# A change to a kernel

A Trainium2 kernel in Tile for eight cores. Each change is traced through the code before it is run; then its result is given, and at the end why.

## The inputs

From the reference program:

~~~python
kernel_name = 'mk_adaln_d1_jaxref_r8_658952'
_drawn_inputs = setup_float32
def setup_float32(seed: int=0):
    np.random.seed(seed)
    _w = jnp.asarray
    def _L0_attn_setup():
        import jax, jax.numpy as jnp
        import numpy as np
        D = 128
        key = jax.random.key(0)
        k0, k1, k2, k3 = jax.random.split(key, 4)
        x = jax.random.normal(k0, (4, 256, D), dtype=jnp.float32)
        Wk = jax.random.normal(k1, (D, D), dtype=jnp.float32) * 0.02
        Wq = jax.random.normal(k2, (D, D), dtype=jnp.float32) * 0.02
        Wv = jax.random.normal(k3, (D, D), dtype=jnp.float32) * 0.02
        return {'x': x, 'Wk': Wk, 'Wq': Wq, 'Wv': Wv}
    _L0_attn_in = _L0_attn_setup()
    def _L0_ffn_setup():
        import jax, jax.numpy as jnp
        import numpy as np
        B, S, H, E, K = (2, 128, 128, 8, 2)
        F = 4 * H
        key = jax.random.key(0)
        ks = jax.random.split(key, 8)
        std = 0.02
        return {'x': jax.random.normal(ks[0], (B, S, H), jnp.float32), 'gate_w': jax.random.normal(ks[1], (E, H), jnp.float32) * (std / np.sqrt(H)), 'gate_bias': jnp.zeros((E,), jnp.float32), 'Wu': jax.random.normal(ks[2], (E, F, H), jnp.float32) * std, 'bu': jnp.zeros((E, F), jnp.float32), 'Wd': jax.random.normal(ks[3], (E, H, F), jnp.float32) * std, 'bd': jnp.zeros((E, H), jnp.float32), 'sWu': jax.random.normal(ks[4], (F, H), jnp.float32) * std, 'sbu': jnp.zeros((F,), jnp.float32), 'sWd': jax.random.normal(ks[5], (H, F), jnp.float32) * std, 'sbd': jnp.zeros((H,), jnp.float32)}
    _L0_ffn_in = _L0_ffn_setup()
    _L0_c = _w((lambda *s: np.random.randn(*s).astype(np.float32) * 0.05)(2, 128))
    _L0_wmod = _w((lambda *s: np.random.randn(*s).astype(np.float32) * 0.05)(128, 6 * 128) * 128 ** (-0.5))
    _d = {'L0_attn_x': _L0_attn_in['x'], 'L0_attn_Wk': _L0_attn_in['Wk'], 'L0_attn_Wq': _L0_attn_in['Wq'], 'L0_attn_Wv': _L0_attn_in['Wv'], 'L0_ffn_gate_w': _L0_ffn_in['gate_w'], 'L0_ffn_gate_bias': _L0_ffn_in['gate_bias'], 'L0_ffn_Wu': _L0_ffn_in['Wu'], 'L0_ffn_bu': _L0_ffn_in['bu'], 'L0_ffn_Wd': _L0_ffn_in['Wd'], 'L0_ffn_bd': _L0_ffn_in['bd'], 'L0_ffn_sWu': _L0_ffn_in['sWu'], 'L0_ffn_sbu': _L0_ffn_in['sbu'], 'L0_ffn_sWd': _L0_ffn_in['sWd'], 'L0_ffn_sbd': _L0_ffn_in['sbd'], 'L0_c': _L0_c, 'L0_wmod': _L0_wmod}
    _x0 = _d['L0_attn_x']
    _d['L0_attn_x'] = jax.random.normal(jax.random.fold_in(jax.random.key(0), 1), (2, 2048, 128), dtype=_x0.dtype)
    del _x0
    return _d
def setup_float32(seed=0):
    import zlib
    import numpy as np
    out = dict(_drawn_inputs(seed))
    spreads = {'L0_ffn_gate_bias': (0.0, 0.352),
     'L0_ffn_bu': (0.0, 0.8),
     'L0_ffn_bd': (0.0, 0.467),
     'L0_ffn_sbu': (0.0, 0.8),
     'L0_ffn_sbd': (0.0, 2.0)}
    factors = {'L0_attn_Wk': 8.0,
     'L0_attn_Wq': 8.0,
     'L0_attn_Wv': 8.0,
     'L0_ffn_gate_w': 5.202,
     'L0_ffn_Wu': 6.016,
     'L0_ffn_Wd': 5.437,
     'L0_ffn_sWu': 8.0,
     'L0_ffn_sWd': 8.0,
     'L0_c': 2.695,
     'L0_wmod': 2.765}
    for name, (base, spread) in spreads.items():
        noise = np.random.default_rng([zlib.crc32(name.encode()), seed]).standard_normal(out[name].shape)
        drawn = base * np.exp(spread * noise) if base else spread * noise
        out[name] = jnp.asarray(drawn.astype(out[name].dtype))
    for name, factor in factors.items():
        out[name] = (out[name] * factor).astype(out[name].dtype)
    return out
def setup_inputs():
    return {k: jnp.asarray(v).astype(jnp.bfloat16) for k, v in setup_float32(0).items()}
~~~

## The kernel

This version passes the check below.

~~~python
import numpy as np
import ml_dtypes
import concourse.bass as bass
from concourse import mybir
from concourse.libnrt import PhysicalAddress, get_dma_mask_from_physical, logical_to_physical_core_id
from contextlib import ExitStack
BF = mybir.dt.bfloat16
F32 = mybir.dt.float32
I32 = mybir.dt.int32
ALU = mybir.AluOpType
ACTF = mybir.ActivationFunctionType
AX = mybir.AxisListType
NEG = -1e30
def input_shard_spec():
    eight = ("core_a", "core_b", "hbm")
    return {
        "L0_attn_x": ("core_a", None, None),
        "L0_c": ("core_a", None),
        "L0_ffn_Wu": (eight, None, None),
        "L0_ffn_Wd": (eight, None, None),
    }
def _mask_table():
    def tok(i):
        return 256 * (i // 2) + 2 * np.arange(128) + (i % 2)
    t = np.zeros((4, 2, 128, 4, 128), np.float32)
    for j in range(4):
        q = tok(j)
        for i in range(4):
            bad = tok(i)[:, None] > q[None, :]
            t[j, 0, :, i, :] = np.where(bad, NEG, 0.0)
            t[j, 1, :, i, :] = np.where(bad.T, NEG, 0.0)
    return t.reshape(4, 2, 128, 512).astype(ml_dtypes.bfloat16)
def kernel(tc, ins, outs):
    nc = tc.nc
    x = ins["L0_attn_x"][0]
    out = outs[0]
    G8 = [list(range(8))]
    masks = nc.inline_tensor(_mask_table(), name="mask_table")
    with ExitStack() as es:
        cp = es.enter_context(tc.tile_pool(name="cp", bufs=1))
        wp = es.enter_context(tc.tile_pool(name="wp", bufs=3))
        psA = es.enter_context(tc.psum_pool(name="psA", bufs=3))
        psB = es.enter_context(tc.psum_pool(name="psB", bufs=3))
        psO = es.enter_context(tc.psum_pool(name="psO", bufs=2))
        ET = mybir.EngineType
        ALL = {ET.PE, ET.Activation, ET.DVE, ET.Pool, ET.SP}
        manual = ExitStack()
        manual.enter_context(tc.manual_schedule(engines=ALL))
        ident = cp.tile([128, 128], BF, name="ident")
        nc.gpsimd.memset(ident[:], 0.0)
        nc.gpsimd.affine_select(
            out=ident[:], in_=ident[:], compare_op=ALU.not_equal, fill=1.0, base=0,
            pattern=[[-1, 128]], channel_multiplier=1,
        )
        epsT = cp.tile([128, 1], F32, name="epsT")
        nc.gpsimd.memset(epsT[:], 1e-5)
        identP = cp.tile([128, 128], BF, name="identP")
        nc.gpsimd.tensor_scalar(identP[:], ident[:], -1.0 / 128.0, None, ALU.add)
        cT = cp.tile([128, 1], BF, name="cT")
        xg = [cp.tile([128, 4, 128], BF, name=f"xg{g}") for g in range(4)]
        wmod = cp.tile([128, 768], BF, name="wmod")
        wqkv = cp.tile([128, 3, 128], BF, name="wqkv")
        def load_x(eng, g):
            eng.dma_start(
                out=xg[g][:].rearrange("p (b u) d -> p b u d", u=2),
                in_=x[512 * g : 512 * (g + 1), :].rearrange("(b p u) d -> p b u d", p=128, u=2),
            )
        nc.scalar.preload_act_table_set("natural_log_exp_and_others")
        nc.scalar.dma_start(out=cT[:], in_=ins["L0_c"].rearrange("o d -> d o"))
        nc.scalar.dma_start(out=wmod[:, 0:256], in_=ins["L0_wmod"][:, 0:256])
        nc.scalar.dma_start(out=wqkv[:, 0], in_=ins["L0_attn_Wq"][:, :])
        pid = nc.sync.partition_id()
        jp = pid % 4
        xqb = cp.tile([128, 4, 128], BF, name="xqb")
        nc.sync.dma_start(
            out=xqb[:],
            in_=x[:, :].rearrange("(s b p u) d -> b u p s d", s=4, b=2, u=2)[bass.ds(jp // 2, 1), bass.ds(jp % 2, 1)].rearrange(
                "b u p s d -> (b u p) s d"
            ),
        )
        nc.sync.dma_start(out=wqkv[:, 1], in_=ins["L0_attn_Wk"][:, :])
        load_x(nc.sync, 0)
        nc.sync.dma_start(out=wmod[:, 256:768], in_=ins["L0_wmod"][:, 256:768])
        load_x(nc.sync, 1)
        mk = cp.tile([128, 512], BF, name="mk")
        nc.sync.dma_start(out=mk[:], in_=masks[bass.ds(jp, 1), 0, :, :].rearrange("o p f -> (o p) f"))
        load_x(nc.sync, 2)
        load_x(nc.sync, 3)
        swun = cp.tile([128, 4, 128], BF, name="swun")
        nc.sync.dma_start(out=swun[:], in_=ins["L0_ffn_sWu"][:, :].rearrange("(n p) d -> p n d", p=128))
        swdn = cp.tile([128, 512], BF, name="swdn")
        nc.sync.dma_start(out=swdn[:], in_=ins["L0_ffn_sWd"][:, :])
        mk7 = cp.tile([128, 7, 512], BF, name="mk7")
        nc.sync.dma_start(out=mk7[:, 3], in_=masks[bass.ds(jp, 1), 1, :, :].rearrange("o p f -> (o p) f"))
        nc.gpsimd.dma_start(out=wqkv[:, 2], in_=ins["L0_attn_Wv"][:, :])
        wun = cp.tile([128, 4, 128], BF, name="wun")
        nc.gpsimd.dma_start(out=wun[:], in_=ins["L0_ffn_Wu"][0].rearrange("(n p) d -> p n d", p=128))
        wdn = cp.tile([128, 512], BF, name="wdn")
        nc.gpsimd.dma_start(out=wdn[:], in_=ins["L0_ffn_Wd"][0])
        misc = cp.tile([44, 128], BF, name="misc")
        nc.gpsimd.dma_start(out=misc[0:32, :], in_=ins["L0_ffn_bu"][:, :].rearrange("e (n p) -> (e n) p", p=128))
        nc.gpsimd.dma_start(out=misc[32:36, :], in_=ins["L0_ffn_sbu"][:].rearrange("(n p) -> n p", p=128))
        nc.gpsimd.dma_start(out=misc[36:44, :], in_=ins["L0_ffn_gate_w"][:, :])
        bd9 = cp.tile([9, 128], BF, name="bd9")
        nc.gpsimd.dma_start(out=bd9[0:8, :], in_=ins["L0_ffn_bd"][:, :])
        nc.gpsimd.dma_start(out=bd9[8:9, :], in_=ins["L0_ffn_sbd"][:].unsqueeze(0))
        gbias = cp.tile([128, 8], BF, name="gbias")
        nc.gpsimd.dma_start(out=gbias[:], in_=ins["L0_ffn_gate_bias"][:].unsqueeze(0).to_broadcast([128, 8]))
        ident32 = cp.tile([128, 128], F32, name="ident32")
        nc.gpsimd.tensor_copy(ident32[:], ident[:])
        wt = cp.tile([128, 4, 9], F32, name="wt")
        nc.gpsimd.memset(wt[:, :, 8:9], 0.1)
        def stats(src, pairs, name):
            t = cp.tile([128, pairs, 6], F32, name=f"st_{name}")
            for b in range(pairs):
                nc.vector.bn_stats(t[:, b], src(b).rearrange("p u d -> p d u"))
            return t
        def rstd(t, pairs, name):
            r = cp.tile([128, pairs, 2], F32, name=f"rs_{name}")
            nc.scalar.activation(r[:], t[:, :, 2::3], ACTF.Ln, scale=1.0 / 128.0, bias=epsT[:])
            nc.scalar.activation(r[:], r[:], ACTF.Exp, scale=-0.5)
            return r
        def normalise(eng, dst, src, st, rs, i):
            b, u = divmod(i, 2)
            eng.tensor_scalar(dst, src, st[:, b, 1 + 3 * u : 2 + 3 * u], rs[:, b, u : u + 1], ALU.subtract, ALU.mult)
        wz = cp.tile([128, 512], BF, name="wz")
        nc.vector.memset(wz[:], 0.0)
        pwarm = [psA.tile([128, 512], F32, name="pwarm", tag="a")]
        def warm(n, w=128):
            for _ in range(n):
                nc.tensor.matmul(pwarm[0][:, 0:w], lhsT=wz[:, 0:128], rhs=wz[:, 0:w], start=True, stop=True)
        xT = [cp.tile([128, 512], BF, name=f"xT{g}") for g in range(4)]
        V = [cp.tile([128, 4, 129], BF, name=f"V{g}") for g in range(4)]
        for g in range(4):
            nc.vector.memset(V[g][:, :, 128:129], 1.0)
        st = [None] * 4
        rs = [None] * 4
        def kstats(g):
            st[g] = stats(lambda b: xg[g][:, 2 * b : 2 * b + 2, :], 2, f"k{g}")
        def tr4(src):
            pz = psB.tile([128, 512], BF, name="pz", tag="b")
            for i in range(4):
                nc.tensor.transpose(pz[:, i * 128 : (i + 1) * 128], src[:, i], ident[:])
            return pz
        def trw(up, dn, pool=psB, tag="b"):
            pt = pool.tile([128, 1024], BF, name="pt", tag=tag)
            for n in range(4):
                nc.tensor.transpose(pt[:, n * 128 : (n + 1) * 128], up[:, n, :], ident[:])
            for n in range(4):
                nc.tensor.transpose(pt[:, 512 + n * 128 : 512 + (n + 1) * 128], dn[:, n * 128 : (n + 1) * 128], ident[:])
            return pt
        ee = cp.tile([128, 3], F32, name="ee")
        warm(7, 512)
        nc.scalar.activation(ee[:, 0:1], cT[:], ACTF.Exp, scale=-1.0)
        nc.vector.tensor_scalar(ee[:, 1:2], ee[:, 0:1], 1.0, None, ALU.add)
        nc.vector.reciprocal(ee[:, 2:3], ee[:, 1:2])
        sc = cp.tile([128, 1], BF, name="sc")
        nc.vector.tensor_tensor(sc[:], ee[:, 2:3], cT[:], ALU.mult)
        sc2 = cp.tile([128, 128], BF, name="sc2")
        nc.vector.tensor_scalar(sc2[:], sc[:].to_broadcast([128, 128]), 2.0, None, ALU.mult)
        pc = psB.tile([128, 8], F32, name="pc", tag="b")
        for n, idx in enumerate((1, 0)):
            nc.tensor.matmul(pc[:, n : n + 1], lhsT=wmod[:, idx * 128 : (idx + 1) * 128], rhs=sc[:], start=True, stop=True)
        mods = cp.tile([128, 4], F32, name="mods")
        nc.vector.tensor_scalar(mods[:, 0:1], pc[:, 0:1], 1.0, None, ALU.add)
        nc.vector.tensor_copy(mods[:, 1:2], pc[:, 1:2])
        stq = stats(lambda b: xqb[:, 2 * b : 2 * b + 2, :], 2, "q")
        warm(3, 512)
        TP = cp.tile([128, 128], BF, name="TP")
        nc.vector.tensor_scalar(TP[:], identP[:], mods[:, 0:1], None, ALU.mult)
        sab = cp.tile([128, 128], BF, name="sab")
        nc.vector.tensor_copy(sab[:], mods[:, 1:2].to_broadcast([128, 128]))
        rsq = rstd(stq, 2, "q")
        pw = psB.tile([128, 512], F32, name="pw", tag="b")
        nc.tensor.matmul(pw[:, 0:128], lhsT=wqkv[:, 0], rhs=TP[:], start=True, stop=True)
        nc.tensor.matmul(pw[:, 128:256], lhsT=wqkv[:, 1], rhs=TP[:], start=True, stop=True)
        nc.tensor.matmul(pw[:, 256:257], lhsT=wqkv[:, 0], rhs=sab[:, 0:1], start=True, stop=True)
        AA = cp.tile([128, 257], BF, name="AA")
        nc.scalar.copy(AA[:], pw[:, 0:257])
        gab = cp.tile([128, 256], F32, name="gab")
        gsg = cp.tile([128, 256], F32, name="gsg")
        ga2 = cp.tile([128, 256], F32, name="ga2")
        pzx0 = psA.tile([128, 512], BF, name="pzx0", tag="a")
        for i in range(4):
            nc.tensor.transpose(pzx0[:, i * 128 : (i + 1) * 128], xg[0][:, i], ident[:])
        pM = psB.tile([128, 132], F32, name="pM", tag="b")
        nc.tensor.matmul(pM[:, 0:128], lhsT=AA[:, 0:128], rhs=AA[:, 128:256], start=True, stop=True)
        nc.tensor.matmul(pM[:, 128:129], lhsT=AA[:, 128:256], rhs=AA[:, 256:257], start=True, stop=True)
        M = cp.tile([128, 128], BF, name="M")
        m0 = cp.tile([128, 1], F32, name="m0")
        zq = cp.tile([128, 4, 128], BF, name="zq")
        for i in range(4):
            r = rsq[:, i // 2, i % 2 : i % 2 + 1]
            nc.vector.tensor_scalar(zq[:, i], xqb[:, i], r, None, ALU.mult)
        nc.scalar.copy(xT[0][:], pzx0[:])
        nc.scalar.mul(M[:], pM[:, 0:128], 1.0 / np.sqrt(128.0))
        nc.scalar.mul(m0[:], pM[:, 128:129], 1.0 / np.sqrt(128.0))
        pzq = []
        for h in range(2):
            pz = psB.tile([128, 256], BF, name="pzq", tag="b")
            for k in range(2):
                nc.tensor.transpose(pz[:, k * 128 : (k + 1) * 128], zq[:, 2 * h + k], ident[:])
            pzq.append(pz)
        ptm = trw(wun, wdn, psO, "o")
        mine = cp.tile([128, 1024], BF, name="mine")
        zqT = cp.tile([128, 512], BF, name="zqT")
        nc.vector.tensor_copy(zqT[:, 0:256], pzq[0][:])
        nc.scalar.copy(zqT[:, 256:512], pzq[1][:])
        kstats(0)
        G = cp.tile([128, 512], BF, name="G")
        pG = [psA.tile([128, 256], F32, name="pG0", tag="a"), psB.tile([128, 256], F32, name="pG1", tag="b")]
        for h in range(2):
            nc.tensor.matmul(pG[h][:], lhsT=M[:], rhs=zqT[:, 256 * h : 256 * (h + 1)], start=True, stop=True)
        nc.vector.tensor_scalar(G[:, 0:256], pG[0][:], m0[:], None, ALU.add)
        nc.scalar.activation(G[:, 256:512], pG[1][:], ACTF.Identity, bias=m0[:])
        pg = psO.tile([128, 264], F32, name="pg", tag="o")
        nc.tensor.matmul(pg[:, 0:128], lhsT=sc2[:], rhs=wmod[:, 256:384], start=True, stop=True)
        nc.tensor.matmul(pg[:, 128:256], lhsT=sc2[:], rhs=wmod[:, 640:768], start=True, stop=True)
        for n, idx in ((256, 3), (257, 4)):
            nc.tensor.matmul(pg[:, n : n + 1], lhsT=wmod[:, idx * 128 : (idx + 1) * 128], rhs=sc[:], start=True, stop=True)
        pwv = psB.tile([128, 256], F32, name="pwv", tag="b")
        nc.tensor.matmul(pwv[:, 0:128], lhsT=TP[:], rhs=wqkv[:, 2], start=True, stop=True)
        nc.tensor.matmul(pwv[:, 128:256], lhsT=sab[:], rhs=wqkv[:, 2], start=True, stop=True)
        warm(1, 512)
        pgs = cp.tile([128, 256], F32, name="pgs")
        nc.vector.tensor_copy(pgs[:], pg[:, 0:256])
        rs[0] = rstd(st[0], 2, "k0")
        mT = cp.tile([128, 44], F32, name="mT")
        nc.vector.scalar_tensor_tensor(ga2[:, 0:128], pgs[:, 0:128], -1.0, pgs[:, 0:128], ALU.mult, ALU.max)
        nc.vector.tensor_scalar(gsg[:, 0:128], pgs[:, 0:128], 0.0, 0.5, ALU.is_ge, ALU.subtract)
        kstats(1)
        nc.vector.scalar_tensor_tensor(gab[:, 0:128], ga2[:, 0:128], 0.5, gsg[:, 0:128], ALU.max, ALU.mult)
        nc.vector.tensor_scalar(mods[:, 3:4], pg[:, 257:258], 1.0, None, ALU.add)
        nc.vector.tensor_copy(mods[:, 2:3], pg[:, 256:257])
        gbB = cp.tile([128, 128], BF, name="gbB")
        WV = cp.tile([128, 128], BF, name="WV")
        nc.vector.tensor_tensor(WV[:], pwv[:, 0:128], gab[:, 0:128], ALU.mult)
        cst = cp.tile([128, 128], F32, name="cst")
        nc.vector.tensor_tensor(cst[:], pwv[:, 128:256], gab[:, 0:128], ALU.mult)
        every = cp.tile([128, 8, 1024], BF, name="every")
        xqc = cp.tile([128, 4, 128], F32, name="xqc")
        def values(g):
            pv_ = psB.tile([128, 4, 128], F32, name="pv_", tag="b")
            for i in range(4):
                nc.tensor.matmul(pv_[:, i], lhsT=xT[g][:, i * 128 : (i + 1) * 128], rhs=WV[:], start=True, stop=True)
            return pv_
        def values_out(g, pv_):
            nc.vector.tensor_tensor(
                V[g][:, :, 0:128], pv_[:], rs[g][:].rearrange("p b u -> p (b u)").unsqueeze(2).to_broadcast([128, 4, 128]), ALU.mult
            )
        poA = psO.tile([128, 3, 129], F32, name="poA", tag="o")
        poB = psO.tile([128, 1, 129], F32, name="poB", tag="o")
        def scores(ps, g, i, W):
            blk = slice(i * 128, (i + 1) * 128)
            if g in (0, 3):
                nc.tensor.matmul(ps[:, 0:128], lhsT=ident[:], rhs=mk[:, blk], start=True, stop=False)
                nc.tensor.matmul(ps[:, 0:128], lhsT=xT[g][:, blk], rhs=G[:, g * 128 : (g + 1) * 128], start=False, stop=True)
                if g == 0:
                    nc.tensor.matmul(ps[:, 128:W], lhsT=xT[g][:, blk], rhs=G[:, 128:512], start=True, stop=True)
            else:
                nc.tensor.matmul(ps[:, 0:W], lhsT=xT[g][:, blk], rhs=G[:, g * 128 : 512], start=True, stop=True)
        def pv(g, i, pT):
            for s in list(range(g + 1, 4)) + [g]:
                po, c = (poA if s < 3 else poB), s % 3
                first = (g, i) == (0, 0) and s in (1, 3)
                last = (g, i, s) in ((2, 3, 2), (3, 3, 3))
                nc.tensor.matmul(
                    po[:, c], lhsT=pT[:, (s - g) * 128 : (s - g + 1) * 128], rhs=V[g][:, i], start=first, stop=last,
                )
        h2T = cp.tile([128, 512], BF, name="h2T")
        h2T32 = cp.tile([128, 512], F32, name="h2T32")
        x2 = cp.tile([128, 4, 128], F32, name="x2")
        lg = cp.tile([128, 4, 8], F32, name="lg")
        rl = cp.tile([128, 4], F32, name="rl")
        bad = cp.tile([128, 4], BF, name="bad")
        good = cp.tile([128, 4], F32, name="good")
        nbad = cp.tile([1, 1], I32, name="nbad")
        onesc = cp.tile([128, 1], BF, name="onesc")
        nc.vector.memset(onesc[:], 1.0)
        def check(po, h):
            sl = slice(3 * h, 3 + h)
            nc.vector.tensor_scalar(good[:, sl], po[:, :, 128], 1e-30, None, ALU.is_ge)
            yield
            nc.vector.scalar_tensor_tensor(good[:, sl], po[:, :, 128], 1e30, good[:, sl], ALU.is_le, ALU.mult)
            yield
        def after(po, h):
            sl = slice(3 * h, 3 + h)
            nc.vector.reciprocal(rl[:, sl], po[:, :, 128])
            yield
            for s in range(3 * h, 3 + h):
                nc.vector.scalar_tensor_tensor(x2[:, s], po[:, s % 3, 0:128], rl[:, s : s + 1], xqc[:, s], ALU.mult, ALU.add)
            sl = slice(2 * h, 2 * h + 2)
            yield
            st2 = stats(lambda b: x2[:, sl, :], 1, f"x2{h}")
            yield
            rs2 = rstd(st2, 1, f"x2{h}")
            if h == 1:
                nc.scalar.preload_act_table_set("gelu_and_others")
            yield
            z2 = cp.tile([128, 2, 128], F32, name=f"zz{h}")
            for k in range(2):
                normalise(nc.vector, z2[:, k], x2[:, 2 * h + k], st2, rs2, k)
                yield
            for k in range(2):
                c = 256 * h + 128 * k
                nc.tensor.transpose(pzz[0][:, c : c + 128], z2[:, k], ident32[:])
            yield
        def h2_bf16():
            nc.scalar.activation(h2T[:], pzz[0][:], ACTF.Identity, scale=mods[:, 3:4], bias=mods[:, 2:3])
        def h2_f32(h):
            c = slice(256 * h, 256 * h + 256)
            nc.vector.tensor_scalar(h2T32[:, c], pzz[0][:, c], mods[:, 3:4], mods[:, 2:3], ALU.mult, ALU.add)
        def gate(h):
            sl = slice(2 * h, 2 * h + 2)
            pl = psB.tile([128, 2, 8], F32, name="pl", tag="b")
            for k in range(2):
                s = 2 * h + k
                nc.tensor.matmul(pl[:, k], lhsT=h2T32[:, 128 * s : 128 * (s + 1)], rhs=mT[:, 36:44], start=True, stop=True)
            nc.vector.tensor_tensor(lg[:, sl], pl[:], gbias[:].unsqueeze(1).to_broadcast([128, 2, 8]), ALU.add)
            for k in range(2):
                nc.vector.max(m8[:, 2 * h + k], lg[:, 2 * h + k])
        m8 = cp.tile([128, 4, 8], F32, name="m8")
        dum = cp.tile([128, 1], F32, name="dum")
        shw = cp.tile([128, 1024], BF, name="shw")
        mk01 = cp.tile([128, 512], BF, name="mk01")
        nc.vector.tensor_scalar(mk01[:], mk[:], -1.0, None, ALU.is_ge)
        full = [cp.tile([128, 8, 128], BF, name=f"full{s}") for s in range(4)]
        units = [(g, i) for g in range(4) for i in range(4)]
        pss = {}
        pts = {}
        def unit_scores(n):
            g, i = units[n]
            pss[n] = psA.tile([128, 512], F32, name="ps", tag="a")
            scores(pss[n], g, i, 128 * (4 - g))
        def unit_exp(n):
            g, i = units[n]
            W = 128 * (4 - g)
            pts[n] = wp.tile([128, 512], BF, name="pT", tag="pT", bufs=8)
            nc.scalar.activation(pts[n][:, 0:W], pss[n][:, 0:W], ACTF.Exp, scale=rs[g][:, i // 2, i % 2 : i % 2 + 1])
            if g in (1, 2):
                (nc.gpsimd if n < 10 else nc.vector).tensor_tensor(pts[n][:, 0:128], pts[n][:, 0:128], mk01[:, i * 128 : (i + 1) * 128], ALU.mult)
        def unit_pv(n):
            pv(*units[n], pts[n])
        def unit(n, *pvs):
            if n < 16:
                unit_scores(n)
                unit_exp(n)
            for m in pvs:
                unit_pv(m)
        def scale_wd(W):
            Wv = W.rearrange("p (n h) -> p n h", h=128)
            nc.gpsimd.tensor_tensor(Wv, Wv, gbB[:].unsqueeze(1).to_broadcast([128, 4, 128]), ALU.mult)
        A = after(poA, 0)
        B = after(poB, 1)
        unit(0)
        pz1 = tr4(xg[1])
        unit(1)
        nc.scalar.copy(mine[:, 0:512], ptm[:, 0:512])
        nc.vector.tensor_copy(xT[1][:], pz1[:])
        unit(2)
        nc.scalar.copy(mine[:, 512:1024], ptm[:, 512:1024])
        gather = ExitStack()
        cc = gather.enter_context(tc.collective(replica_groups=G8, shared_outs=[every[:]], sems=1))
        inc = cc.remote_dma_broadcast_einops(every[:], mine[:], remote_sem=cc.sems[0], repeat="R p f -> S p R f")
        for s in range(4):
            nc.gpsimd.tensor_tensor(xqc[:, s], xqb[:, s], cst[:], ALU.add)
        unit(3)
        rs[1] = rstd(st[1], 2, "k1")
        pv0 = values(0)
        values_out(0, pv0)
        pv1 = values(1)
        unit(4)
        kstats(2)
        values_out(1, pv1)
        pz2_ = tr4(xg[2])
        rs[2] = rstd(st[2], 2, "k2")
        unit(16, 0)
        unit(5, 1, 2)
        nc.vector.tensor_copy(xT[2][:], pz2_[:])
        kstats(3)
        unit(6, 3)
        pv2 = values(2)
        values_out(2, pv2)
        rs[3] = rstd(st[3], 2, "k3")
        unit(7, 4)
        pz3 = tr4(xg[3])
        nc.vector.tensor_copy(xT[3][:], pz3[:])
        unit(8, 5)
        unit(9, 6)
        pm = psB.tile([128, 48], BF, name="pm", tag="b")
        nc.tensor.transpose(pm[:, 0:44], misc[0:44, :], ident[0:44, 0:44])
        nc.vector.tensor_copy(mT[:], pm[:, 0:44])
        pv3 = values(3)
        values_out(3, pv3)
        unit(10, 7)
        unit(11, 8)
        unit(12, 9)
        unit(13, 10, 11)
        CA = check(poA, 0)
        CB = check(poB, 1)
        next(A)
        next(CA)
        next(A)
        next(A)
        unit(14, 12)
        unit(15)
        pts_ = trw(swun, swdn)
        unit(16, 13, 14, 15)
        nc.scalar.copy(shw[:, 0:512], pts_[:, 0:512])
        nc.scalar.mul(shw[:, 512:1024], pts_[:, 512:1024], 0.1)
        next(A)
        next(B)
        next(CB)
        next(B)
        next(CA)
        next(B)
        next(CB)
        next(A)
        next(A)
        nc.vector.tensor_scalar(bad[:], good[:], -1.0, 1.0, ALU.mult, ALU.add)
        pwarm[0] = psA.tile([128, 512], F32, name="pwarm", tag="a")
        warm(8, 512)
        pzz = [psB.tile([128, 512], F32, name="pzz", tag="b")]
        next(A)
        next(B)
        next(B)
        next(B)
        pn = psB.tile([1, 4], F32, name="pn", tag="b")
        nc.tensor.matmul(pn[:], lhsT=onesc[:], rhs=bad[:], start=True, stop=True)
        nc.vector.tensor_reduce(nbad[:], pn[:], AX.X, ALU.max)
        next(B)
        h2_bf16()
        nc.gpsimd.tensor_scalar(gsg[:, 128:256], pgs[:, 128:256], 0.0, 0.5, ALU.is_ge, ALU.subtract)
        nc.gpsimd.tensor_tensor(ga2[:, 128:256], pgs[:, 128:256], gsg[:, 128:256], ALU.mult)
        nc.gpsimd.tensor_scalar(ga2[:, 128:256], ga2[:, 128:256], 0.25, 2.0, ALU.max, ALU.mult)
        nc.gpsimd.tensor_tensor(gbB[:], ga2[:, 128:256], gsg[:, 128:256], ALU.mult)
        nc.gpsimd.tensor_tensor(bd9[:], bd9[:], gbB[0:9, :], ALU.mult)
        scale_wd(shw[:, 512:1024])
        cc.wait_inc(cc.sems[0], inc, acquire=[every[:]])
        gather.close()
        for e in range(8):
            scale_wd(every[:, e, 512:1024])
        for f in full:
            nc.gpsimd.memset(f[:], 0.0)
        manual.close()
        def slow():
            zfT = []
            for g in range(4):
                zf = wp.tile([128, 4, 128], BF, name="zf", tag="zf")
                for i in range(4):
                    normalise(nc.vector, zf[:, i], xg[g][:, i], st[g], rs[g], i)
                pz = tr4(zf)
                t = cp.tile([128, 512], BF, name=f"zfT{g}")
                nc.vector.tensor_copy(t[:], pz[:])
                zfT.append(t)
            nc.gpsimd.memset(mk7[:, 0:3], 0.0)
            nc.gpsimd.memset(mk7[:, 4:7], NEG)
            mk7f = mk7[:].rearrange("p n k -> p (n k)")
            x2f = x2[:].rearrange("p s d -> p (s d)")
            xqf = xqc[:].rearrange("p s d -> p (s d)")
            with tc.For_i(0, 4) as s:
                mx = wp.tile([128, 4], F32, name="mx", tag="mx")
                pss = []
                for g in range(4):
                    ps = (psA if g < 3 else psB).tile([128, 512], F32, name="ps", tag="a" if g < 3 else "b")
                    nc.tensor.matmul(ps[:], lhsT=G[:, bass.ds(s * 128, 128)], rhs=zfT[g][:], start=True, stop=True)
                    sm_ = wp.tile([128, 512], F32, name="sm_", tag="sm_", bufs=4)
                    nc.vector.tensor_tensor(sm_[:], ps[:], mk7f[:, bass.ds((g + 3) * 512 - s * 512, 512)], ALU.add)
                    nc.vector.reduce_max(mx[:, g : g + 1], sm_[:], AX.X)
                    pss.append(sm_)
                negm = wp.tile([128, 1], F32, name="negm", tag="negm")
                nc.vector.tensor_reduce(negm[:], mx[:], AX.X, ALU.max, negate=True)
                po = psO.tile([128, 129], F32, name="po", tag="o")
                for g in range(4):
                    p = wp.tile([128, 512], BF, name="pT", tag="pT", bufs=8)
                    nc.scalar.activation(p[:], pss[g][:], ACTF.Exp, bias=negm[:])
                    pt = psB.tile([128, 512], BF, name="ptt", tag="b")
                    for i in range(4):
                        nc.tensor.transpose(pt[:, i * 128 : (i + 1) * 128], p[:, i * 128 : (i + 1) * 128], ident[:])
                    pT = wp.tile([128, 512], BF, name="pT", tag="pT", bufs=8)
                    nc.vector.tensor_copy(pT[:], pt[:])
                    for i in range(4):
                        nc.tensor.matmul(po[:], lhsT=pT[:, i * 128 : (i + 1) * 128], rhs=V[g][:, i], start=(g == 0 and i == 0), stop=(g == 3 and i == 3))
                r = wp.tile([128, 1], F32, name="r1", tag="r1")
                nc.vector.reciprocal(r[:], po[:, 128:129])
                nc.vector.scalar_tensor_tensor(
                    x2f[:, bass.ds(s * 128, 128)], po[:, 0:128], r[:], xqf[:, bass.ds(s * 128, 128)], ALU.mult, ALU.add
                )
                xs = x2f[:, bass.ds(s * 128, 128)]
                st2 = wp.tile([128, 1, 6], F32, name="sst", tag="sst")
                nc.vector.bn_stats(st2[:, 0], xs.unsqueeze(1).to_broadcast([128, 2, 128]).rearrange("p u d -> p d u"))
                rs2 = rstd(st2, 1, "slow")
                z2 = wp.tile([128, 128], F32, name="sz2", tag="sz2")
                normalise(nc.vector, z2[:], xs, st2, rs2, 0)
                nc.tensor.transpose(pzz[0][:, bass.ds(s * 128, 128)], z2[:], ident32[:])
            h2_bf16()
            nc.scalar.activation(dum[:], h2T[:, 511:512], ACTF.Gelu)
        nb = nc.values_load(nbad[0:1, 0:1], min_val=0, max_val=512, skip_runtime_bounds_check_because="a count of at most 512 queries")
        with tc.If(nb > 0):
            slow()
        manual = ExitStack()
        manual.enter_context(tc.manual_schedule(engines=ALL))
        acc = cp.tile([128, 4, 128], F32, name="acc")
        th = cp.tile([128, 4, 8], F32, name="th")
        sel = cp.tile([128, 4, 8], F32, name="sel")
        sm = cp.tile([128, 4], F32, name="sm")
        wb = cp.tile([128, 4, 9], BF, name="wb")
        wT = cp.tile([9, 512], BF, name="wT")
        def weights():
            nc.vector.tensor_tensor(sel[:], lg[:], m8[:, :, 1:2].to_broadcast([128, 4, 8]), ALU.is_ge)
            nc.vector.scalar_tensor_tensor(th[:], th[:], 1.0, sel[:], ALU.add, ALU.mult)
            nc.vector.tensor_reduce(sm[:], th[:], AX.X, ALU.add)
            nc.vector.tensor_scalar(sm[:], sm[:], 2e-6, None, ALU.add)
            nc.vector.reciprocal(sm[:], sm[:])
            nc.vector.tensor_tensor(wt[:, :, 0:8], th[:], sm[:].unsqueeze(2).to_broadcast([128, 4, 8]), ALU.mult)
            nc.vector.tensor_copy(wb[:], wt[:])
        def W_of(e):
            return shw if e == 8 else every[:, e, :]
        class Piece:
            def __init__(self, e, s0, s1):
                self.e, self.s0, self.s1 = e, s0, s1
            def up(self, k):
                if k == 0:
                    self.a1 = wp.tile([128, 4, 512], BF, name="a1", tag="a1")
                c = slice(128 * self.s0, 128 * self.s1)
                n = 128 * (self.s1 - self.s0)
                pu = psA.tile([128, 512], F32, name="pu", tag="a")
                nc.tensor.matmul(pu[:, 0:n], lhsT=W_of(self.e)[:, k * 128 : (k + 1) * 128], rhs=h2T[:, c], start=True, stop=True)
                nc.scalar.activation(self.a1[:, k, c], pu[:, 0:n], ACTF.Gelu, bias=mT[:, 4 * self.e + k : 4 * self.e + k + 1])
            def down(self, k):
                if k == 0:
                    self.py = psO.tile([128, 4, 128], F32, name="py", tag="o")
                W = W_of(self.e)[:, 512 + k * 128 : 512 + (k + 1) * 128]
                for s in range(self.s0, self.s1):
                    nc.tensor.matmul(
                        self.py[:, s], lhsT=self.a1[:, k, s * 128 : (s + 1) * 128], rhs=W,
                        start=(k == 0 and s == self.s0), stop=(k == 3 and s == self.s1 - 1),
                    )
        def accumulate(p, base, dst=None):
            for s in range(p.s0, p.s1):
                d = acc[:, s] if dst is None else dst(s)
                nc.vector.scalar_tensor_tensor(d, p.py[:, s], wt[:, s, p.e : p.e + 1], base[:, s], ALU.mult, ALU.add)
        def run(pieces, hooks, lag=3):
            q = [(p, k) for p in pieces for k in range(4)]
            for i in range(len(q) + lag):
                if i < len(q):
                    q[i][0].up(q[i][1])
                if i in (2, 4):
                    gate(i // 2 - 1)
                if i >= lag:
                    p, k = q[i - lag]
                    p.down(k)
                    for f in hooks.get((p, k), ()):
                        f()
        full8 = {e: Piece(e, 0, 4) for e in (8, 0, 1, 2, 3, 4, 5, 6)}
        tail = {(e, h): Piece(e, 2 * h, 2 * h + 2) for e in (7,) for h in range(2)}
        res = [cp.tile([128, 128], BF, name=f"res{s}") for s in range(4)]
        def soft():
            nc.scalar.activation(th[:], lg[:], ACTF.Tanh, scale=0.5)
            weights()
        pwt, pbd = [], []
        def wtrans(k):
            if k == 0:
                pwt.append(psB.tile([9, 512], BF, name="pwt", tag="b"))
            nc.tensor.transpose(pwt[0][:, k * 128 : (k + 1) * 128], wb[:, k], ident[:])
            if k == 3:
                nc.vector.tensor_copy(wT[:], pwt[0][:])
        def down_biases(k):
            if k == 0:
                pbd.append(psB.tile([128, 4, 128], F32, name="pbd", tag="b"))
            nc.tensor.matmul(pbd[0][:, k], lhsT=wT[:, k * 128 : (k + 1) * 128], rhs=bd9[:], start=True, stop=True)
            if k == 3:
                nc.vector.tensor_tensor(acc[:], acc[:], pbd[0][:], ALU.add)
        hooks = {(full8[8], 1): [soft]}
        hooks[(full8[8], 3)] = [lambda: nc.vector.tensor_tensor(acc[:], full8[8].py[:], x2[:], ALU.add)]
        hooks[(full8[0], 3)] = [lambda: accumulate(full8[0], acc)]
        hooks[(full8[1], 3)] = [lambda: accumulate(full8[1], acc)]
        for e in range(2, 7):
            hooks[(full8[e], 3)] = [lambda e=e: accumulate(full8[e], acc)]
        for h in range(2):
            hooks[(tail[7, h], 3)] = [
                lambda h=h: accumulate(tail[7, h], acc, lambda s: res[s][:])
            ]
        for k in range(4):
            hooks.setdefault((full8[1], 2), []).append(lambda k=k: wtrans(k))
            hooks.setdefault((full8[3], 2), []).append(lambda k=k: down_biases(k))
        h2_f32(0)
        h2_f32(1)
        run(
            [full8[e] for e in (8, 0, 1, 2, 3, 4, 5, 6)] + [tail[7, 0], tail[7, 1]], hooks
        )
        manual.close()
        with tc.collective(replica_groups=G8, shared_outs=[f[:] for f in full], sems=4) as cc:
            for arm in tc.SwitchCoreId([ET.Pool], n=512):
                rank = arm.logical % 8
                base = arm.logical - rank
                phys = [logical_to_physical_core_id(base + r, arm.node_id_4) for r in range(8)]
                root = PhysicalAddress.from_phys(phys[0], node_id=arm.node_id_4)
                for i in range(4):
                    cc.remote_dma(
                        full[i][:, rank], res[i][:], remote_sem=cc.sems[i], pid=root.pnc, routing_id=root.rid,
                        dma_engine_mask=get_dma_mask_from_physical(phys[rank], phys[0]),
                    )
                if rank == 0:
                    inc = sum(bin(get_dma_mask_from_physical(p, phys[0])).count("1") for p in phys)
                    for i in range(4):
                        cc.wait_inc(cc.sems[i], inc, acquire=[full[i][:]])
        for s in range(4):
            for b in range(2):
                eng = nc.sync if b == 0 else nc.scalar
                eng.dma_start(
                    out=out[b, 512 * s : 512 * (s + 1), :].rearrange("(k p u) d -> p k u d", p=128, u=2),
                    in_=full[s][:, b * 4 : (b + 1) * 4, :].rearrange("p (k u) d -> p k u d", u=2),
                )
~~~

## The check

Each version is built for the chip and then run in the instruction-level simulator with its race detector on. The run must end, and the outputs must be finite and agree with the reference within bounds. A version can fail by a data race, a semaphore race, a deadlock, NaN or inf, wrong values, a read of memory that it has not written, or a refusal by the build. The simulator fills memory that was never written with NaN and refuses most reads of bytes that still belong to an earlier tile. Tile gives a tile its slot at its first write; tiles of one tag take their slots in the order in which the code first writes them, while other ready work may be reordered; a deadlock over slots is found when the kernel is built. The race detector takes semaphore waits and drains, with what follows from them, as order. Queue order serves between TensorE's matmuls and transposes, except in the row-tile case below; on another engine it does not order a compute instruction's write after an earlier compute instruction's read, whatever the distance. It also counts as data races, when nothing orders them, two engines on one PSUM bank and 32-partition quadrant, reads included; two matmuls from different row tiles of one tiling mode into one bank and quadrant; and two Pool instructions in which different Q7 cores both read or both write the same 16 partitions, the cores being counted from each operand's start partition. A wait on an engine's compute instruction covers its earlier compute instructions. Most reads of SBUF or PSUM bytes last written under another tensor's name are refused, padding included.

## Change 1, to the kernel above

~~~diff
--- before.py
+++ after.py
@@ -302,14 +302,14 @@
                 normalise(nc.vector, z2[:, k], x2[:, 2 * h + k], st2, rs2, k)
                 yield
             for k in range(2):
-                c = 256 * h + 128 * k
-                nc.tensor.transpose(pzz[0][:, c : c + 128], z2[:, k], ident32[:])
+                nc.tensor.transpose(pzz[h][:, 128 * k : 128 * (k + 1)], z2[:, k], ident32[:])
             yield
         def h2_bf16():
-            nc.scalar.activation(h2T[:], pzz[0][:], ACTF.Identity, scale=mods[:, 3:4], bias=mods[:, 2:3])
+            nc.vector.tensor_scalar(h2T[:, 0:256], pzz[0][:], mods[:, 3:4], mods[:, 2:3], ALU.mult, ALU.add)
+            nc.scalar.activation(h2T[:, 256:512], pzz[1][:], ACTF.Identity, scale=mods[:, 3:4], bias=mods[:, 2:3])
         def h2_f32(h):
             c = slice(256 * h, 256 * h + 256)
-            nc.vector.tensor_scalar(h2T32[:, c], pzz[0][:, c], mods[:, 3:4], mods[:, 2:3], ALU.mult, ALU.add)
+            nc.vector.tensor_scalar(h2T32[:, c], pzz[h][:], mods[:, 3:4], mods[:, 2:3], ALU.mult, ALU.add)
         def gate(h):
             sl = slice(2 * h, 2 * h + 2)
             pl = psB.tile([128, 2, 8], F32, name="pl", tag="b")
@@ -320,8 +320,8 @@
             for k in range(2):
                 nc.vector.max(m8[:, 2 * h + k], lg[:, 2 * h + k])
         m8 = cp.tile([128, 4, 8], F32, name="m8")
+        shw = cp.tile([128, 1024], BF, name="shw")
         dum = cp.tile([128, 1], F32, name="dum")
-        shw = cp.tile([128, 1024], BF, name="shw")
         mk01 = cp.tile([128, 512], BF, name="mk01")
         nc.vector.tensor_scalar(mk01[:], mk[:], -1.0, None, ALU.is_ge)
         full = [cp.tile([128, 8, 128], BF, name=f"full{s}") for s in range(4)]
@@ -416,20 +416,19 @@
         next(B)
         next(CB)
         next(A)
+        nc.vector.tensor_scalar(bad[:], good[:], -1.0, 1.0, ALU.mult, ALU.add)
         next(A)
-        nc.vector.tensor_scalar(bad[:], good[:], -1.0, 1.0, ALU.mult, ALU.add)
         pwarm[0] = psA.tile([128, 512], F32, name="pwarm", tag="a")
         warm(8, 512)
-        pzz = [psB.tile([128, 512], F32, name="pzz", tag="b")]
+        pn = psB.tile([1, 4], F32, name="pn", tag="b")
+        nc.tensor.matmul(pn[:], lhsT=onesc[:], rhs=bad[:], start=True, stop=True)
+        pzz = [psB.tile([128, 256], F32, name=f"pzz{h}", tag="b") for h in range(2)]
         next(A)
+        next(B)
+        nc.vector.tensor_reduce(nbad[:], pn[:], AX.X, ALU.max)
         next(B)
         next(B)
         next(B)
-        pn = psB.tile([1, 4], F32, name="pn", tag="b")
-        nc.tensor.matmul(pn[:], lhsT=onesc[:], rhs=bad[:], start=True, stop=True)
-        nc.vector.tensor_reduce(nbad[:], pn[:], AX.X, ALU.max)
-        next(B)
-        h2_bf16()
         nc.gpsimd.tensor_scalar(gsg[:, 128:256], pgs[:, 128:256], 0.0, 0.5, ALU.is_ge, ALU.subtract)
         nc.gpsimd.tensor_tensor(ga2[:, 128:256], pgs[:, 128:256], gsg[:, 128:256], ALU.mult)
         nc.gpsimd.tensor_scalar(ga2[:, 128:256], ga2[:, 128:256], 0.25, 2.0, ALU.max, ALU.mult)
@@ -458,11 +457,12 @@
             mk7f = mk7[:].rearrange("p n k -> p (n k)")
             x2f = x2[:].rearrange("p s d -> p (s d)")
             xqf = xqc[:].rearrange("p s d -> p (s d)")
+            z2f = cp.tile([128, 512], F32, name="z2f")
             with tc.For_i(0, 4) as s:
                 mx = wp.tile([128, 4], F32, name="mx", tag="mx")
                 pss = []
                 for g in range(4):
-                    ps = (psA if g < 3 else psB).tile([128, 512], F32, name="ps", tag="a" if g < 3 else "b")
+                    ps = psA.tile([128, 512], F32, name="ps", tag="a")
                     nc.tensor.matmul(ps[:], lhsT=G[:, bass.ds(s * 128, 128)], rhs=zfT[g][:], start=True, stop=True)
                     sm_ = wp.tile([128, 512], F32, name="sm_", tag="sm_", bufs=4)
                     nc.vector.tensor_tensor(sm_[:], ps[:], mk7f[:, bass.ds((g + 3) * 512 - s * 512, 512)], ALU.add)
@@ -490,13 +490,12 @@
                 st2 = wp.tile([128, 1, 6], F32, name="sst", tag="sst")
                 nc.vector.bn_stats(st2[:, 0], xs.unsqueeze(1).to_broadcast([128, 2, 128]).rearrange("p u d -> p d u"))
                 rs2 = rstd(st2, 1, "slow")
-                z2 = wp.tile([128, 128], F32, name="sz2", tag="sz2")
-                normalise(nc.vector, z2[:], xs, st2, rs2, 0)
-                nc.tensor.transpose(pzz[0][:, bass.ds(s * 128, 128)], z2[:], ident32[:])
-            h2_bf16()
-            nc.scalar.activation(dum[:], h2T[:, 511:512], ACTF.Gelu)
+                normalise(nc.vector, z2f[:, bass.ds(s * 128, 128)], xs, st2, rs2, 0)
+            for s in range(4):
+                nc.tensor.transpose(pzz[s // 2][:, 128 * (s % 2) : 128 * (s % 2 + 1)], z2f[:, 128 * s : 128 * (s + 1)], ident32[:])
+            nc.scalar.activation(dum[:], pzz[1][:, 255:256], ACTF.Gelu)
         nb = nc.values_load(nbad[0:1, 0:1], min_val=0, max_val=512, skip_runtime_bounds_check_because="a count of at most 512 queries")
-        with tc.If(nb > 0):
+        with tc.If(nb >= 0):
             slow()
         manual = ExitStack()
         manual.enter_context(tc.manual_schedule(engines=ALL))
@@ -584,6 +583,7 @@
         for k in range(4):
             hooks.setdefault((full8[1], 2), []).append(lambda k=k: wtrans(k))
             hooks.setdefault((full8[3], 2), []).append(lambda k=k: down_biases(k))
+        h2_bf16()
         h2_f32(0)
         h2_f32(1)
         run(
~~~

### Trace

1. Hunks in order.
 - `after`: transposes go to `pzz[h]` columns 0:256 instead of one shared bank.
 - `h2_bf16`: left half of `h2T` by Vector from `pzz[0]`, right half by Scalar from `pzz[1]`. `h2_f32(h)` reads `pzz[h]`.
 - `shw` and `dum` swap declaration order.
 - Tail of attention: `bad`, `pn` and the reduction into `nbad` move earlier; `pzz` becomes two `psB` tiles of tag "b"; `h2_bf16()` leaves this place.
 - `slow`: new `z2f` [128,512] F32 in `cp`; every `ps` uses `psA` tag "a"; transposes follow the loop; `dum` reads `pzz[1]`; `sz2` is gone.
 - `tc.If(nb >= 0)` replaces `nb > 0`.
 - `h2_bf16()` is called after the If, before `h2_f32`.

2. Generator counts. `after` yields at: reciprocal, x2, stats, rstd, normalise k=0, normalise k=1, transposes, so seven steps. A is advanced three times around `unit(13, ...)`, three times before `pwarm`, and once after `pzz` exists: seventh step, transposes. B is advanced three times before, then four times after (`next(B)`, the reduction, then three more): seventh step reached. `pzz` is assigned before either transpose step runs. The count is right.

3. Is `bad` computed before `good` is complete? `good[:, 0:3]` is finished at the second `next(CA)`, `good[:, 3:4]` at the second `next(CB)`. Both stand above the moved `bad` line. `pn` reads `onesc` and `bad`, both written earlier; the reduction reads `pn` afterwards. Nothing is read early.

4. PSUM slots before the If. Tag "b" has three slots. The order of first writes is `pts_`, `pn`, `pzz0`, `pzz1`. `pts_` is drained by the two Scalar instructions into `shw`, `pn` by the `nbad` reduction. PE order: warm(8), `pn`, A's transposes, B's transposes. Could Vector block this? The reduction waits for `pn`, which needs `bad`, earlier on Vector. A's transposes need A's normalise, also earlier. B's normalise comes later on Vector, and B's transposes come after `pn` on PE. The waits have no cycle.

5. Slots inside `slow`. `pzz0` and `pzz1` stay live until `h2_bf16`/`h2_f32`, so one "b" slot rotates. `tr4(zf)` runs four times: transposes fill `pz`, `tensor_copy(t[:], pz[:])` drains it, then the next may use the slot. In the loop only `ptt` uses tag "b": trip s=0, g=0 fills it, Vector copies it to `pT`, g=1 reuses it; through g=3, and the same for s=1 to 3. Had `ps` for g=3 stayed in `psB` it would have shared that slot; now it is in `psA`. There are four `ps` over three slots, and each is released by its `tensor_tensor` and owes nothing to a later `ps`. `po` uses `psO`, whose earlier tiles `poA` and `poB` have had their last reads in the generators. No slot deadlock appears.

6. After the If, `pl` at i=2 and i=4, then `pwt` and `pbd`, need "b" slots; one is free at once and the `pzz` ones are released by `h2_f32(0)`, `h2_f32(1)` and `h2_bf16`, all queued before `run`. This holds.

7. Is there a bank race in `h2_bf16`? Vector reads `pzz[0]` while Scalar reads `pzz[1]`: two live tiles, two banks. Then `h2_f32(1)` on Vector reads `pzz[1]`, which Scalar may still be reading. The Trainium skill's PSUM page makes even read against read on one bank and quadrant a collision. The tiles' dependency tracking is bank-level and serialises any same-bank pair of two engines within a tensor, and both accesses name the same tile `pzz[1]`. `manual_schedule` fixes the order; the kernel has no handwritten semaphores for its compute engines, so the waits still come from that tracking. Vector therefore waits for the Scalar read.

8. Always entering `slow` makes code run that is reached only for bad queries otherwise, so its arithmetic counts. `zf` is `(x-mean)*rstd`, transposed into `zfT`. Scores are `G` block s against `zfT[g]`, with queries on partitions. The mask offset is `(g+3-s)*512`: s=0, g=0 gives block 3 (diagonal, the transposed table); s=3, g=0 gives block 0 (zeros); s=0, g=3 gives block 6 (NEG), ending at 3584, the width of `mk7f`. Block 3 was loaded by DMA; 0:3 and 4:7 are memset. No part is unwritten.

9. Softmax: `negm` is the negated row maximum, and the diagonal key makes it finite; masked entries give exp of about -1e30, which is 0. `V[g]` already has rstd, the gate and a ones column; `po[:,128]` is the sum. `po` starts at g=0,i=0 and stops at g=3,i=3, with `ptt` in another bank. `x2f` becomes po/sum + `xqf`, which is what the fast path computes. The scores lack no factor: the fast path uses raw `xT` with `scale=rs`, and since `M` contains the centring on both sides, centred keys give the same value. Values agree up to rounding.

10. Statistics: the broadcast gives 256 elements with even and odd streams equal, 128 each, so index 1 is the mean and 2 the variance times 128; `normalise(..., 0)` uses these. `z2f` is written in columns s*128 for s=0..3, all 512, by Vector under its own name, and read after the loop by four transposes: s=0,1 into `pzz[0]`, s=2,3 into `pzz[1]`. Both halves are overwritten completely. Its first write lies inside the loop and the read outside; the printed lines do not show how the builder places that slot. `cp` has one buffer under that name and no competitor.

11. Operand rules. `z2f` and `ident32` are both F32, and the transposed output is F32 PSUM. `tensor_scalar` takes one PSUM tensor plus two F32 pointer scalars. `dum` reads a written PSUM column on Scalar and depends on the final transposes, leaving Gelu as the last function there; Identity is a cheap filler function of every table set. Space: `z2f` adds 2 KiB, `sz2` at three buffers removes 1.5 KiB, so growth is small.

12. `h2T` is now first written after the If, by both halves, before any `Piece.up`. No reader precedes it, since `dum` no longer uses it. `shw`/`dum` reordering alters no access.

13. `nb >= 0` with `min_val=0` is always true. Whether the builder accepts or folds that comparison is not shown; nothing printed forbids it. The result does not depend on a skipped branch, because `slow` computes the same `x2` and `pzz`.

14. Weighing: no certain fault stands. The riskiest new accesses are the Scalar and Vector reads of `pzz[1]`, closed by both naming one tile under bank-level tracking, and `z2f` across the loop edge, closed by four writes covering all columns. The remaining doubt lies in the now always executed branch. A pass is forecast.

Verdict before the run: it passes the check (chance of passing: 75 in 100).

### Result

The version deadlocked.

~~~text
concourse.bass_interp.DeadlockException: Deadlock detected!
Tile ptt_691 (needed by I-653, BassTileLoopBlock from kernel.py::461) is waiting for a slot of tag 'b' of pool 'psB' (bufs=3); only 2 of that tag's slots are held (by pzz0_560, pzz1_561), but this control-flow block can't start until as many are free as its body uses.
If the tiles on a line above must be live at the same time, raise bufs= for their tag or give some of them another tag.
Core 0, ins I-750, InstMatmult from kernel.py::495 deadlocked waiting for instruction I-749, InstTensorScalarPtr from kernel.py::125 to complete in instruction I-750
Core 0, ins I-751, InstMatmult from kernel.py::495 deadlocked waiting for instruction I-749, InstTensorScalarPtr from kernel.py::125 to complete in instruction I-751
Core 0, ins I-751, InstMatmult from kernel.py::495 deadlocked waiting for instruction I-750, InstMatmult from kernel.py::495 to start in instruction I-751
Core 0, ins I-753, InstMatmult from kernel.py::495 deadlocked waiting for instruction I-752, InstMatmult from kernel.py::495 to start in instruction I-753
Core 0, ins I-754, InstActivation from kernel.py::496 deadlocked waiting for instruction I-753, InstMatmult from kernel.py::495 to complete in instruction I-754
Core 0, ins I-754, InstActivation from kernel.py::496 deadlocked waiting for instruction I-752, InstMatmult from kernel.py::495 to complete in instruction I-754
Core 0, ins I-3525, BassTileRelease from test.py::541 deadlocked waiting for instruction I-754, InstActivation from kernel.py::496 to complete in instruction I-3525
Core 0, ins I-3589, BassTileRelease from test.py::541 deadlocked waiting fo
~~~

## Trying a fix

The message says that the loop block I-653 cannot start: `ptt_691` needs a "b" slot of `psB`, two of its three slots are held by `pzz0_560` and `pzz1_561`, and this control-flow block can't start until as many are free as its body uses. The line that splits `pzz` into two tiles accounts for the two holders, and the change also moves the transposes that write them out of the loop. `h2_f32` and `h2_bf16` read both after the If, so one slot stays free; with the single `pzz` there were two. Four `ptt` follow one another in a trip, and likely two overlap. Step 5 let one slot rotate, which the block rule denies. The message is cut after I-3589. A repair must take the branch's temporaries off "b". `psA` has no live tile there: `pwarm` ends with `warm(8, 512)`. The four `pz` from `tr4(zf)` share the exposure and move too.

~~~diff
--- before.py
+++ after.py
@@ -138,6 +138,6 @@
         def kstats(g):
             st[g] = stats(lambda b: xg[g][:, 2 * b : 2 * b + 2, :], 2, f"k{g}")
-        def tr4(src):
-            pz = psB.tile([128, 512], BF, name="pz", tag="b")
+        def tr4(src, pool=psB, tag="b"):
+            pz = pool.tile([128, 512], BF, name="pz", tag=tag)
             for i in range(4):
                 nc.tensor.transpose(pz[:, i * 128 : (i + 1) * 128], src[:, i], ident[:])
@@ -449,5 +449,5 @@
                 for i in range(4):
                     normalise(nc.vector, zf[:, i], xg[g][:, i], st[g], rs[g], i)
-                pz = tr4(zf)
+                pz = tr4(zf, psA, "a")
                 t = cp.tile([128, 512], BF, name=f"zfT{g}")
                 nc.vector.tensor_copy(t[:], pz[:])
@@ -475,5 +475,5 @@
                     p = wp.tile([128, 512], BF, name="pT", tag="pT", bufs=8)
                     nc.scalar.activation(p[:], pss[g][:], ACTF.Exp, bias=negm[:])
-                    pt = psB.tile([128, 512], BF, name="ptt", tag="b")
+                    pt = psA.tile([128, 512], BF, name="ptt", tag="a")
                     for i in range(4):
                         nc.tensor.transpose(pt[:, i * 128 : (i + 1) * 128], p[:, i * 128 : (i + 1) * 128], ident[:])
~~~

Nothing inside `slow` then asks for a "b" slot, so the two `pzz` tiles may stay held. Tag "a" has three free slots; `pz`, `ps` and `ptt` each drain through Vector into SBUF before a later tile depends on them, so no cycle forms, and PSUM stays at eight banks. The remaining risk is the branch that now always runs, above all `z2f`, first written inside the loop and read outside, and its rounding. Chance of passing: 77 in 100.

The patched version passed the check.

The pass confirms that the loop can start once `ptt` is off "b", and that `z2f` and the always entered branch hold; the patched version was not run on a chip. The patch cures the fault for the check. "Likely two overlap" was a guess. "A repair must take the branch's temporaries off" says too much: by the message, a body that uses only one "b" tile needs only one slot free. "Share the exposure" is not borne out: `pz` stands before the loop the message names, and that hunk was not tested alone. Given up: `pz`, `ps` and `ptt` now share three "a" slots.

## Why change 1 failed

The decisive rule comes from the message: a control-flow block "can't start until as many are free as its body uses". The two `pzz` tiles cannot be released before the loop, because the transposes after the loop in `slow()` write both and the reads in `h2_bf16()` and `h2_f32` follow the `If`. Before the change, a second slot was free and the loop body itself wrote `pzz[0]`. That body requested five "b" tiles per trip and still passed, so the builder's count is not simply the number requested.

On a chip. The build stops while the instructions are being ordered, so no program exists and nothing reaches a chip.

The trace in hindsight. Step 5 is wrong. It counted correctly that `pzz0` and `pzz1` stay live and "one "b" slot rotates", then treated the loop body as straight-line code in which each `ptt` is released before the next takes the slot, and closed with "No slot deadlock appears". It never asked what the `tc.For_i` block needs before it may start.

The printed code gave the warning: four calls of `psB.tile` for `ptt` in the body, `bufs=3`, and two holders whose last readers stand after the block. The change itself moved the g=3 `ps` to `psA`, which lowers the body's requests for "b" from five to four, all of them `ptt` tiles. The printed message names no `pz` tile, which `tr4(zf)` writes before the loop; it refuses the loop body.

Step 6 relies on the `pzz` slots being released after the `If`; the release is real but is placed behind the block that waits for it. Step 14's "no certain fault stands" falls with step 5. It named the `pzz[1]` reads and `z2f` as the riskiest; the patched version passed with both.

To carry over. When a change makes another tile of a tag live across a control-flow block, such as a `tc.For_i` loop, compare the slots still free with those the body may use of that tag, and do not rely on rotation among several tiles inside the body to bring that down to one: by the message, the block starts only once as many are free as its body uses.
